# A change to a kernel

A Trainium2 kernel in raw Bass. Each change is traced through the code before it is run; then its result is given, and at the end why.

## The inputs

The reference program's inputs, by name, type and shape:

~~~text
x: float32 [4, 512, 512]
ctx_2048: float32 [4, 1024, 512]
g_xattn: float32 [1]
g_ffn: float32 [1]
L0_xattn_wq: float32 [512, 512]
L0_xattn_bq: float32 [512]
L0_xattn_wkv: float32 [1024, 512]
L0_xattn_bkv: float32 [1024]
L0_xattn_wp: float32 [512, 512]
L0_xattn_bp: float32 [512]
L0_ffn_gate_w: float32 [512, 1536]
L0_ffn_up_w: float32 [512, 1536]
L0_ffn_down_w: float32 [1536, 512]
L0_ffn_gate_scale: float32 [1536]
L0_ffn_up_scale: float32 [1536]
L0_ffn_down_scale: float32 [512]
~~~

## The kernel

This version passes the check below. Parts that the changes do not touch are left out, as marked.

~~~python
from contextlib import ExitStack
import numpy as np
import concourse.bass as bass
from concourse import mybir
ALU = mybir.AluOpType
ACT = mybir.ActivationFunctionType
AX = mybir.AxisListType
F32 = mybir.dt.float32
F16 = mybir.dt.float16
BF16 = mybir.dt.bfloat16
U16 = mybir.dt.uint16
P = 128
B, N, C = 4, 512, 512
M = 1024
H, DH = 16, 32
F = 1536
HG = P // DH
G = H // HG
CT, NT, MT, FT = C // P, N // P, M // P, F // P
SCALE = 1.0 / float(np.sqrt(DH))
# ... lines 21 to 35 stand in the diff
CHAIN_LAST = (["DEN"] + [f"O{t}" for t in range(NT)] + [f"OQT{c}" for c in range(CT)]
              + [f"PROJ{t}" for t in range(NT)] + [f"X2T{c}" for c in range(CT)])
CHAIN = (["V0"] + CHAIN_LAST[0:5] + ["V1", "V2", "V3"] + CHAIN_LAST[5:9] + ["V4"] + CHAIN_LAST[9:13]
         + ["V5", "V6", "V7"] + TURNED + CHAIN_LAST[13:])
WIDE = HI_SEQ + FFN_SEQ
D_SEQ, D_SEQ_LAST = CHAIN + WIDE, CHAIN_LAST + FFN_SEQ
D_BANK = {n: k % 8 for k, n in enumerate(CHAIN)}
D_BANK.update({n: FREE_RING[k % 4] for k, n in enumerate(WIDE)})
D_BANK_LAST = {n: k % 8 for k, n in enumerate(D_SEQ_LAST)}
def quads(g, a=0, b=2 * NT):
    return [("Q", g, i) for i in range(a, b)]
def pairs(g, a=0, b=4 * NT):
# ... lines 48 to 57 stand in the diff
DOWN_LIST = [("S", 1, 0)] + quads(2, 1)
DOWN_STEPS = {f"DOWN{t}": DOWN_LIST[2 * t:2 * t + 2] for t in range(NT)}
# ... lines 60 to 66 stand in the diff
FULLS, FULL_AT, FREE_BEFORE, PREVIOUS = 0, {}, {}, {}
_frees, _before = 0, None
for _b in range(B):
# ... lines 70 to 76 stand in the diff
UNITS = G * MT
P_SLOTS = 8
ADDED, ADDED_LAST = (0, 2, 4, 6), (0, 1, 2, 3, 4, 5)
POOL_ADDS = (G - 1) * len(ADDED) * HG
DVE_ADDS = len(ADDED_LAST) * HG
CTX_CHUNK = 128
CHUNKS = M // CTX_CHUNK
# ... lines 84 to 98 stand in the diff
    return sum(n[0] not in "SX" for n in A_SEQ0[:A_SEQ0.index(name) + 1])
def hi_count(b, name):
    return b * len(HI_SEQ) + (HI_SEQ0 if b == 0 else HI_SEQ).index(name) + 1
def by_dve(name):
    return name[:2] not in ("OQ", "GU", "SX", "XT")
D_FREES = sum(map(by_dve, D_SEQ))
# ... lines 105 to 135 left out
        self.eng, self.sem, self.n = eng, sem, 0
# ... lines 137 to 142 left out
def build(nc, ctxT, x, wq, wkvT, wp, gate_w, up_w, down_w, bqT, bkT, bv, bp, gsT, usT, ds,
          g_x, g_f, out):
    with ExitStack() as ctx:
        def sb(name, shape, dt=F32):
            return ctx.enter_context(nc.sbuf_tensor(name, shape, dt))
        def sem(name):
            return ctx.enter_context(nc.semaphore(name))
        ps = ctx.enter_context(nc.psum_tensor("ps", [P, 8, 512], F32))
        identf = sb("identf", [P, P])
        identb = sb("identb", [P, P], BF16)
        onesf = sb("onesf", [P, P])
# ... lines 154 to 156 left out
        wkv_hi = sb("wkv_hi", [P, CT, 2 * C], F16)
        wkv_lo = sb("wkv_lo", [P, CT, 2 * C], F16)
        wqT = sb("wqT", [P, CT, C], BF16)
        wpT = sb("wpT", [P, CT, C], BF16)
# ... lines 161 to 164 left out
        swp_bc = sb("swp_bc", [P, C])
        bp_bc = sb("bp_bc", [P, C])
        ds_bc = sb("ds_bc", [P, C])
        bq_c = sb("bq_c", [P, CT])
        bk_c = sb("bk_c", [P, CT])
        gs_c = sb("gs_c", [P, FT])
        us_c = sb("us_c", [P, FT])
        g_c = sb("g_c", [P, 2])
        tg_c = sb("tg_c", [P, 2])
# ... lines 174 to 179 stand in the diff
        ctx_hi = sb("ctx_hi", [P, CT, M], F16)
        ctx_lo = sb("ctx_lo", [P, CT, M], F16)
        w_in = acc[:, 0:2, :]
        w_mag = acc[:, 2, :].bitcast(BF16).rearrange("p (s n) -> p s n", s=2)
        xres = sb("xres", [P, NT, C])
        vv = sb("vv", [P, MT, C])
        kst = sb("kst", [P, 2, HG, M], F16)
        qst = sb("qst", [P, 2, HG, N], F16)
        xs = sb("xs", [P, NT, C])
# ... lines 189 to 221 left out
        f2 = r1[:, :, :].rearrange("p a n -> p (a n)").bitcast(F16).rearrange(
            "p (s t n) -> p s t n", s=2, t=FT)
        wst = w_up[:, :, :].rearrange("p c f -> p (c f)").bitcast(F32)[:, 0:CT * C].rearrange("p (t c) -> p t c", t=CT)
        wrows = w_down[:, 0:CT, :].bitcast(BF16)
# ... lines 226 to 231 stand in the diff
        rows_ready, wv_low, xr_ready, x_copied = (
            sem("rows_ready"), sem("wv_low"), sem("xr_ready"), sem("x_copied"))
        pool_setup, dve_setup, act_setup, pe_setup, split_hi, pre_step = (
            sem("pool_setup"), sem("dve_setup"), sem("act_setup"), sem("pe_setup"), sem("split_hi"), sem("pre_step"))
        w_loaded = [sem("w_loaded0"), sem("w_loaded1")]
        rows_set = sem("rows_set")
        w_mask, w_magnitude, w_done, w_step = sem("w_mask"), sem("w_magnitude"), sem("w_done"), sem("w_step")
        ctx_in, ctx_hi_done, ctx_ready = sem("ctx_in"), sem("ctx_hi_done"), sem("ctx_ready")
        xs_in, xn_ready, x_in, x_biased, stored, x_done = (
            sem("xs_in"), sem("xn_ready"), sem("x_in"), sem("x_biased"), sem("stored"), sem("x_done"))
        a_full, a_free, a_hi, qt_ready = sem("a_full"), sem("a_free"), sem("a_hi"), sem("qt_ready")
        dve_step, var_ready, rstd_ready = sem("dve_step"), sem("var_ready"), sem("rstd_ready")
        xq_ready, diag_ready, oy_ready, oq_ready, oqt_copied, x2_ready = (
            sem("xq_ready"), sem("diag_ready"), sem("oy_ready"), sem("oq_ready"), sem("oqt_copied"), sem("x2_ready"))
        stack_in = [sem("stack_in0"), sem("stack_in1")]
        m_full, m_free, cm_ready, crow_ready = sem("m_full"), sem("m_free"), sem("cm_ready"), sem("crow_ready")
        s_full, exp_done, p_used = sem("s_full"), sem("exp_done"), sem("p_used")
        p_pool, p_dve, acc_read = sem("p_pool"), sem("p_dve"), sem("acc_read")
        o_full, o_out, den_out = sem("o_full"), sem("o_out"), sem("den_out")
        d_full, d_free, x2_hi, silu_done, fu_ready, f_hi, f_ready = (
            sem("d_full"), sem("d_free"), sem("x2_hi"), sem("silu_done"), sem("fu_ready"),
            sem("f_hi"), sem("f_ready"))
        def bank(n, rows=P, dt=F32):
            v = ps[0:rows, n, :]
            return v if dt == F32 else v.bitcast(dt)
        w_steps = []
        for src, dst in ((gate_w, w_gate), (up_w, w_up)):
            s = src.rearrange("(c p) f -> p c f", p=P)
            for c in range(CT):
                for k in range(F // WCH):
                    w_steps.append((s[:, c, k * WCH:(k + 1) * WCH], dst[:, c, k * WCH:(k + 1) * WCH]))
        s = down_w.rearrange("(c p) f -> p c f", p=P)
        for c in range(FT):
            w_steps.append((s[:, c, :], w_down[:, c, :]))
        assert len(w_steps) == W_STEPS
        block = ctx.enter_context(nc.Block())
# ... lines 268 to 273 stand in the diff
                sp.dma_start(cst[:, :, cols], ctxT[0].rearrange("(c p) m -> p c m", p=P)[:, :, cols]
                             ).then_inc(c0_in[half], 16)
# ... lines 276 to 286 stand in the diff
                for dst4, src in enumerate(sources):
                    for j in range(HG):
                        sp.dma_start(dst_of[dst4 * DH:(dst4 + 1) * DH, g % 2, j, :],
                                     src[j * DH:(j + 1) * DH, g, :]).then_inc(stack_in[g % 2], 16)
            def shift_row(b, g):
                sp.wait_ge(crow_ready, b * G + g + 1)
                sp.dma_start(qst[96:97, g % 2, :, :], crow[0:HG, g % 2, :]).then_inc(stack_in[g % 2], 16)
            def load_x(b):
                sp.dma_start(xs[:, :, :], x[b].rearrange("(t p) c -> p t c", p=P)).then_inc(xs_in, 16)
            def load_residual(b):
                sp.dma_start(xres[:, :, :], x[b].rearrange("(t p) c -> p t c", p=P)).then_inc(x_in, 16)
            for g in range(2):
                sp.wait_ge(a_free, a_free_count(f"K{2 * g + 1}"))
                stack(kst, (khi, khi, klo), g)
                sp.wait_ge(a_free, a_free_count(f"Q{g}"))
                stack(qst, (qhi, qlo, qhi), g)
            load_residual(0)
            sp.wait_ge(xq_ready, NT)
# ... lines 305 to 307 left out
            for b in range(B):
                for g in range(2, G):
                    sp.wait_ge(s_full, pair_count(b, (g - 1) * MT - 1, HG - 1))
# ... lines 311 to 313 left out
                if b < B - 1:
                    sp.wait_ge(d_free, d_free_count(b, "Q0"))
                    stack(qst, (qhi, qlo, qhi), 0)
                    sp.wait_ge(d_free, d_free_count(b, "K1"))
# ... lines 318 to 331 left out
                if b < B - 1:
                    sp.wait_ge(stored, (b + 1) * NT * 16)
                    load_residual(b + 1)
            sp.wait_ge(stored, B * NT * 16)
        @block.gpsimd
        def _(pool):
# ... lines 338 to 343 left out
            nc.gpsimd.memset(onesf[:, :], 1.0).then_inc(pool_setup, 1)
# ... lines 345 to 360 left out
                pool.wait_ge(ctx_ready, n)
            def inverse_deviation(n):
                pool.wait_ge(var_ready, n)
# ... lines 364 to 374 stand in the diff
                pool.wait_ge(w_magnitude, k + 1)
                nc.gpsimd.tensor_tensor(w_in[:, k % 2, :], w_in[:, k % 2, :], w_mag[:, k % 2, :],
                                        ALU.add).then_inc(w_step, 1)
                pool.wait_ge(w_step, k + 1)
                nc.gpsimd.tensor_tensor(w_steps[k][1], w_in[:, k % 2, :], w_mag[:, k % 2, :],
                                        ALU.subtract).then_inc(w_done, 1)
# ... lines 381 to 394 stand in the diff
                    nc.gpsimd.tensor_tensor(xres[:, t, :], xres[:, t, :], bp_bc[:, :], ALU.add).then_inc(x_biased, 1)
            def chunk(b, c):
# ... lines 397 to 399 left out
            def first_units():
                pool.wait_ge(act_setup, 2)
# ... lines 402 to 411 stand in the diff
                    if k % 2 and done < CHUNKS:
                        chunk(1, done)
# ... lines 414 to 416 left out
            def add_units(b):
                for u in range((G - 1) * MT):
# ... lines 419 to 423 left out
                    elif t == ADDED[0]:
                        pool.wait_ge(acc_read, (b - 1) * (G - 1) + g)
# ... lines 426 to 455 left out
        def _(act):
            act.wait_ge(wk_in, 16)
            for c in range(CT):
                nc.scalar.copy(wkv_hi[:, c, 0:C], wkst[:, c, 0:C]).then_inc(split_hi, 1)
            for half in range(2):
                act.wait_ge(c0_in[half], 16)
# ... lines 462 to 480 stand in the diff
                for c in range(CT):
                    act.wait_ge(full, count_of(f"XT{c}"))
                    nc.scalar.copy(xqT[:, c, :], bank(bank_of(f"XT{c}"), dt=BF16)[:, 0:N]).then_inc(x_copied, 1)
            def q_half(n, ct):
                act.wait_ge(qt_ready, n * CT + ct + 1)
                nc.scalar.activation(qhi[:, ct, :], qt[:, ct % 2, :], ACT.Identity,
                                     bias=bq_c[:, ct:ct + 1]).then_inc(a_hi, 1)
            def k_half(full, count, bank_no, n):
                ct, half = divmod(n, 2)
                act.wait_ge(full, count)
                nc.scalar.activation(khi[:, ct, half * 512:(half + 1) * 512], bank(bank_no),
                                     ACT.Identity, bias=bk_c[:, ct:ct + 1]).then_inc(a_hi, 1)
# ... lines 493 to 515 stand in the diff
                for u in range(UNITS):
                    g, t = divmod(u, MT)
                    if u >= 2:
                        act.wait_ge(p_used, b * UNITS + u - 1)
                    for j in range(0, HG, 2):
                        if u >= 2 and added(b, u - 2):
                            if u - 2 < (G - 1) * MT:
# ... lines 523 to 527 left out
                        nc.scalar.activation(prob[:, s:s + 2, :], ps[:, j:j + 2, :], ACT.Exp,
                                             scale=SCALE).then_inc(exp_done, 1)
# ... lines 530 to 535 stand in the diff
                nc.scalar.activation(table[:, :], zero[:, :], ACT.Silu)
                for t in range(NT):
                    act.wait_ge(oy_ready, b * NT + t + 1)
                    nc.scalar.activation(oq[:, t, :], onrm[:, t, :], ACT.Copy, bias=-ROUND).then_inc(oq_ready, 1)
                for c in range(CT):
                    act.wait_ge(d_full, d_full_count(b, f"OQT{c}"))
                    nc.scalar.copy(oqT[:, c, :], bank(d_bank(b, f"OQT{c}"), dt=BF16)[:, 0:N]).then_inc(oqt_copied, 1)
                if b < B - 1:
                    x_turned(d_full, lambda name: d_full_count(b, name), lambda name: d_bank(b, name))
                for c in range(CT):
                    act.wait_ge(d_full, d_full_count(b, f"X2T{c}"))
                    nc.scalar.copy(x2T[:, 0, c, :], bank(d_bank(b, f"X2T{c}"))).then_inc(x2_hi, 1)
# ... lines 548 to 552 left out
                def f_split(i):
                    if i == 0 and b < B - 1:
                        act.wait_ge(d_free, d_free_count(b, f"Q{CT - 1}"))
                    act.wait_ge(fu_ready, b * FT + i + 1)
                    nc.scalar.copy(f2[:, 0, i, :], fus[:, i % 2, :]).then_inc(f_hi, 1)
                for i in range(FT):
# ... lines 559 to 562 left out
                    nc.scalar.activation(tmp[:, i % 2, :], bank(d_bank(b, name)), ACT.Silu,
                                         scale=gs_c[:, i:i + 1]).then_inc(silu_done, 1)
# ... lines 565 to 568 left out
        def _(dve):
# ... lines 570 to 626 left out
            def scale_diagonals():
                for t in range(NT):
                    nc.vector.tensor_scalar(diag[:, t * P:(t + 1) * P], identf[:, :], sx[:, t:t + 1], None,
                                            ALU.mult).then_inc(diag_ready, 1)
            def x_first():
                for ins in normalised(xs, xs):
                    ins.then_inc(xn_ready, 1)
                yield
                dve.wait_ge(xn_ready, NT)
                whole(scales(xs))
                yield
# ... lines 638 to 644 stand in the diff
                yield from moments(xs, halves)
                yield
                dve.wait_ge(rstd_ready, variance_of_x(n))
# ... lines 648 to 666 left out
            def k_low(b, n, bank_no, free):
                ct, half = divmod(n, 2)
                cols = slice(half * 512, (half + 1) * 512)
                dve.wait_ge(a_hi, hi_count(b, f"K{n}"))
                nc.vector.scalar_tensor_tensor(out=klo[:, ct, cols], in0=bank(bank_no),
                                               scalar=bk_c[:, ct:ct + 1], in1=khi[:, ct, cols],
                                               op0=ALU.add, op1=ALU.subtract).then_inc(free, 1)
            def q_scaled(n, src):
                nc.vector.scalar_tensor_tensor(
                    out=qt[:, n % 2, :], in0=src, scalar=sw_q[:, n:n + 1], in1=sx_bc,
                    op0=ALU.mult, op1=ALU.mult).then_inc(qt_ready, 1)
            def q_low(b, n, free):
                dve.wait_ge(a_hi, hi_count(b, f"Q{n}"))
                nc.vector.scalar_tensor_tensor(out=qlo[:, n, :], in0=qt[:, n % 2, :], scalar=bq_c[:, n:n + 1],
                                               in1=qhi[:, n, :], op0=ALU.add, op1=ALU.subtract).then_inc(free, 1)
# ... lines 682 to 687 stand in the diff
                        nc.vector.tensor_scalar(crow[0:HG, g % 2, :], src, CMAX, -CMAX, ALU.min,
                                                ALU.max).then_inc(crow_ready, 1)
                        continue
                    dve.wait_ge(m_full, FULL_AT[b, s])
                    if kind == "Q":
                        t, half = divmod(i, 2)
                        for k in range(2):
                            nc.vector.tensor_reduce(mx[:, g % 2, t, half, 2 * k:2 * k + 2],
                                                    ps[:, QUAD + 2 * k:QUAD + 2 * k + 2, :], AX.X,
                                                    ALU.max).then_inc(m_free, 1)
                    else:
                        t, half, k = i // 4, i // 2 % 2, i % 2
                        nc.vector.tensor_reduce(mx[:, g % 2, t, half, 2 * k:2 * k + 2], ps[:, PAIR:PAIR + 2, :], AX.X,
                                                ALU.max).then_inc(m_free, 1)
                    if i == {"Q": 2 * NT, "P": 4 * NT}[kind] - 1:
                        dve.wait_ge(m_free, (b * G + g + 1) * REDUCES)
                        nc.vector.tensor_reduce(cm[:, :, :], mx[:, g % 2, :, :, :].rearrange("p t h j -> p t j h"),
                                                AX.X, ALU.max).then_inc(cm_ready, 1)
            dve.wait_ge(split_hi, CT)
            for c in range(CT):
                chain(nc.vector.tensor_tensor(wkv_lo[:, c, 0:C], wkst[:, c, 0:C], wkv_hi[:, c, 0:C], ALU.subtract), False)
            for half in range(2):
                for c in range(CT):
                    dve.wait_ge(split_hi, CT + half * CT + c + 1)
                    cols = slice(half * 512, (half + 1) * 512)
                    chain(nc.vector.tensor_tensor(ctx_lo[:, c, cols], cst[:, c, cols], ctx_hi[:, c, cols],
                                                  ALU.subtract), False)
            dve.wait_ge(xs_in, 16)
            whole(moments(xs))
# ... lines 717 to 735 stand in the diff
                for t in range(CT):
                    chain(nc.vector.tensor_scalar(wdiag[:, t * P:(t + 1) * P], identf[:, :], sw_p[:, t:t + 1], None,
                                                  ALU.mult), False)
                assert setup[0] == DVE_SETUP, setup[0]
            w_next = [0]
            def w_magnitudes():
                k = w_next[0]
                if k == W_STEPS:
                    return
                w_next[0] += 1
                dve.wait_ge(w_loaded[k % 2], 16 * (k // 2 + 1))
                if k >= 2:
                    dve.wait_ge(w_done, k - 1)
                nc.vector.tensor_scalar(w_mag[:, k % 2, :].bitcast(U16),
                                        w_in[:, k % 2, :].bitcast(U16).rearrange("p (n h) -> p n h", h=2)[:, :, 1],
                                        0x7F80, None, ALU.bitwise_and).then_inc(w_mask, 1)
                dve.wait_ge(w_mask, k + 1)
                nc.vector.tensor_scalar(w_mag[:, k % 2, :], w_mag[:, k % 2, :], 2.0 ** -6, 1.5 * 2.0 ** 20,
                                        ALU.max, ALU.mult).then_inc(w_magnitude, 1)
            def v_tile(full, count, bank_no, free, mt):
# ... lines 756 to 787 stand in the diff
                        if t == ADDED_LAST[0]:
                            dve.wait_ge(acc_read, b * (G - 1))
# ... lines 790 to 891 left out
        def _(pe):
            def turn(out, blocks, last=None):
                for k, r in enumerate(blocks):
                    ident = identf if r.dtype == F32 else identb
                    mm = nc.tensor.transpose(out[:, k * P:(k + 1) * P], r, ident[:, :])
# ... lines 897 to 899 left out
            def turn_weights(first_bank):
                for c in range(CT):
                    out = bank(first_bank + c // 2, dt=BF16)[:, (c % 2) * C:(c % 2 + 1) * C]
                    mm = turn(out, [wrows[:, t, c * P:(c + 1) * P] for t in range(CT)])
                mm.then_inc(pe_setup, 1)
            def pair(out, terms, last, between=()):
                between = list(between)
                every = len(terms) // (len(between) + 1)
                for k, (l, r) in enumerate(terms):
                    mm = nc.tensor.matmul(out, l, r, start=(k == 0), stop=(k == len(terms) - 1))
# ... lines 910 to 914 left out
            def v_product(out, mt, last, between=()):
                m = slice(mt * P, (mt + 1) * P)
                pair(out, [t for k in range(CT) for t in (
                    (ctx_hi[:, k, m], wkv_hi[:, k, C:2 * C]), (ctx_lo[:, k, m], wkv_hi[:, k, C:2 * C]),
                    (ctx_hi[:, k, m], wkv_lo[:, k, C:2 * C]))], last, between)
            def k_product(out, n, full, between=(), high_first=False):
                ct, half = divmod(n, 2)
# ... lines 922 to 930 left out
            def scales_product(out, full):
                for t in range(NT):
                    mm = nc.tensor.matmul(out[:, t * P:(t + 1) * P], onesf[:, :],
                                          diag[:, t * P:(t + 1) * P], start=True, stop=True)
                mm.then_inc(full, 1)
            def turn_x(out_bank, n, full):
                turn(bank(out_bank, dt=BF16), [xq[:, t, n * P:(n + 1) * P] for t in range(NT)], full)
            def maxima(b, s):
                kind, g, i = s
                before = PREVIOUS[b, s]
                if before is None:
# ... lines 942 to 952 stand in the diff
                    for t in range(NT):
                        mm = nc.tensor.transpose(out[:, t * P:(t + 1) * P], cm[:, t, :], identf[:, :])
                    mm.then_inc(m_full, 1)
                    return
                if i == 0:
                    pe.wait_ge(a_hi, hi_count(b, f"Q{g}" if b == 0 else f"K{2 * g + 1}"))
                if kind == "Q":
                    t, half = divmod(i, 2)
                    heads, first_bank = range(HG), QUAD
                else:
                    t, half, k = i // 4, i // 2 % 2, i % 2
                    heads, first_bank = range(2 * k, 2 * k + 2), PAIR
                for k, j in enumerate(heads):
                    rows = slice(j * DH, (j + 1) * DH)
                    mm = nc.tensor.matmul(bank(first_bank + k), qhi[rows, g, t * P:(t + 1) * P],
                                          khi[rows, g, half * 512:(half + 1) * 512], start=True, stop=True)
                mm.then_inc(m_full, 1)
            def scores(b, u, j):
                g, t = divmod(u, MT)
                if t == 0 and j == 0:
                    pe.wait_ge(stack_in[g % 2], (b * 2 + g // 2 + 1) * STACK_DMAS * 16)
                if u > 0:
# ... lines 975 to 984 stand in the diff
                mm.then_inc(s_full, 1)
            def values(b, u):
                g, t = divmod(u, MT)
# ... lines 988 to 990 left out
                if t == 0 and g >= 1:
                    pe.wait_ge(o_out, b * G + g)
                for j in range(HG):
                    h = g * HG + j
                    mm = nc.tensor.matmul(ps[j * DH:(j + 1) * DH, O_BANK, :],
                                          vv[:, t, h * DH:(h + 1) * DH], prob[:, (u * HG + j) % P_SLOTS, :],
                                          start=(t == 0), stop=(t == MT - 1))
                if t == MT - 1:
                    mm.then_inc(o_full, 1)
                if added(b, u):
                    mm.then_inc(p_used, 1)
            def sums(b, u):
# ... lines 1003 to 1005 left out
                for j in range(HG):
                    mm = nc.tensor.matmul(ps[j * DH:(j + 1) * DH, DEN_BANK, :], esel[:, g, :],
                                          prob[:, (u * HG + j) % P_SLOTS, :],
                                          start=(u == (0 if b == 0 else 1)), stop=(u == UNITS - 1))
                mm.then_inc(p_used, 1)
            def totals(b, g):
# ... lines 1012 to 1015 left out
                for j in range(HG):
                    mm = nc.tensor.matmul(ps[j * DH:(j + 1) * DH, DEN_BANK, :], esel[:, g, :], acc[:, j, :],
                                          start=False, stop=False)
                if g < G - 1:
                    mm.then_inc(acc_read, 1)
            def a_wait(name):
                same = [n for n in A_SEQ0[:A_SEQ0.index(name)] if A_BANK[n] == A_BANK[name]]
                if same and same[-1] in TURNED:
                    pe.wait_ge(x_copied, copies_count(0, same[-1]))
                elif same:
                    pe.wait_ge(a_free, a_free_count(same[-1]))
            for k, name in enumerate(K_SEQ0):
                if k == 0:
                    pe.wait_ge(split_hi, 2 * CT)
                elif k == CT:
                    pe.wait_ge(dve_setup, 3 * CT)
                a_wait(name)
                k_product(bank(A_BANK[name]), int(name[1:]), a_full,
                          [lambda: pe.wait_ge(dve_setup, 2 * CT), lambda: None] if k == 0 else (), high_first=(k == 0))
                if k == 5:
# ... lines 1036 to 1041 stand in the diff
            pe.wait_ge(xq_ready, NT)
            for n in range(CT):
                a_wait(f"XT{n}")
                turn_x(A_BANK[f"XT{n}"], n, a_full)
            pe.wait_ge(x_copied, X_COPIES)
            pe.wait_ge(dve_setup, DVE_WQ + 1)
# ... lines 1048 to 1084 stand in the diff
                    totals(b, G - 1)
                sums(b, UNITS - 1)
                for name in d_seq(b):
                    out_bank = d_bank(b, name)
                    out = bank(out_bank)
                    kind = name.rstrip("0123456789") if name[:3] != "X2T" else "X2T"
                    n = int(name[len(kind):] or 0)
                    ahead = [lambda s=s: maxima(b + 1, s) for s in AHEAD.get(name, [])] if not last else []
                    before = d_before(b, name)
                    if before is None:
                        pass
                    elif before[:2] == "GU":
                        pe.wait_ge(fu_ready, b * FT + int(before[2:]) // 2 + 1)
                    elif before[:3] == "OQT":
                        pe.wait_ge(oqt_copied, b * CT + int(before[3:]) + 1)
                    elif before in TURNED:
                        pe.wait_ge(x_copied, copies_count(b + 1, before))
                    else:
                        pe.wait_ge(d_free, d_free_count(b, before))
# ... lines 1104 to 1110 left out
                    elif kind == "O":
                        if n == 0:
                            pe.wait_ge(o_out, (b + 1) * G)
# ... lines 1114 to 1149 left out
                    else:
                        for i in range(FT):
# ... lines 1152 to 1157 left out
                            for s in range(2):
                                mm = nc.tensor.matmul(out, f2[:, s, i, n * P:(n + 1) * P], w_down[:, i, :],
# ... lines 1160 to 1195 left out
~~~

## The check

Each version is built for the chip and then run in the instruction-level simulator with its race detector on. The run must end, and the outputs must be finite and agree with the reference within bounds. A version can fail by a data race, a semaphore race, a deadlock, NaN or inf, wrong values, a read of memory that it has not written, or a refusal by the build. The simulator fills memory that was never written with NaN and refuses most reads of bytes that still belong to an earlier tile.

## Change 1, to the kernel above

~~~diff
--- before.py
+++ after.py
@@ -21,15 +21,15 @@
 EPS = 1e-5
 ROUND = 1.5 * 2.0 ** 23
 CMAX = 60000.0
-FREE_RING, HEAD_RING, V_RING = (0, 1, 2, 3), (0, 1, 4, 5), (0, 1)
+FREE_RING, HEAD_RING = (0, 1, 2, 3), (0, 1, 2, 3, 4, 5)
 O_BANK, DEN_BANK, QUAD, PAIR = 4, 5, 4, 6
 K_SEQ0 = [f"K{n}" for n in (0, 2, 4, 6, 1, 3, 5, 7)]
 TURNED = ["SX"] + [f"XT{c}" for c in range(CT)]
-A_SEQ0 = K_SEQ0 + TURNED + [f"Q{c}" for c in range(CT)] + [f"V{m}" for m in range(MT)]
-A_BANK = {}
-for _n in A_SEQ0:
-    _ring = V_RING if _n[0] == "V" else HEAD_RING
-    A_BANK[_n] = _ring[(A_SEQ0.index(_n) - (len(A_SEQ0) - MT if _n[0] == "V" else 0)) % len(_ring)]
+EARLY_V = ["V0", "V1"]
+A_SEQ0 = (K_SEQ0 + EARLY_V + TURNED + [f"Q{c}" for c in range(CT)]
+          + [f"V{m}" for m in range(len(EARLY_V), MT)])
+A_BANK = {n: HEAD_RING[k % 6] for k, n in enumerate(A_SEQ0[:-MT + len(EARLY_V)])}
+A_BANK.update({f"V{m}": FREE_RING[m % 4] for m in range(len(EARLY_V), MT)})
 HI_SEQ = [f"Q{c}" for c in range(CT)] + [f"K{n}" for n in range(8)]
 HI_SEQ0 = [n for n in A_SEQ0 if n[0] in "QK"]
 FFN_SEQ = [f"GU{i}" for i in range(2 * FT)] + [f"DOWN{t}" for t in range(NT)]
@@ -48,10 +48,11 @@
     return [("P", g, i) for i in range(a, b)]
 STEPS0 = {"V2": quads(0, 0, 1), "V3": quads(0, 1, 2), "V4": quads(0, 2, 3), "V5": quads(0, 3, 4),
           "V6": quads(0, 4, 6), "V7": quads(0, 6, 8)}
-LEAD0 = quads(1, 0, 1) + [("S", 0, 0)] + quads(1, 1, 4)
-UNIT_LIST0 = (pairs(1, 8) + pairs(2, 0, 1) + [("S", 1, 0)] + pairs(2, 1) + pairs(3, 0, 1) + [("S", 2, 0)]
-              + pairs(3, 1) + [("S", 3, 0)])
-UNIT_STEPS0 = {u: UNIT_LIST0[2 * u:2 * u + 2] for u in range(G * MT)}
+LEAD0 = [("S", 0, 0)] + quads(1, 0, 2)
+UNIT_LIST0 = (pairs(1, 4) + pairs(2, 0, 1) + [("S", 1, 0)] + pairs(2, 1) + pairs(3, 0, 1) + [("S", 2, 0)]
+              + pairs(3, 1, 4) + [("W", 0, 0)] + pairs(3, 4, 8) + [("W", 1, 0)] + pairs(3, 8) + [("S", 3, 0)])
+_sizes = [2] * 7 + [3, 3] + [2] * 23
+UNIT_STEPS0 = {u: UNIT_LIST0[sum(_sizes[:u]):sum(_sizes[:u + 1])] for u in range(G * MT)}
 K_STEPS = {f"K{n}": [s] for n, s in zip(range(2, 8), quads(0, 0, 6))}
 GU_LIST = quads(0, 6, 8) + quads(1, 0, 1) + [("S", 0, 0)] + quads(1, 1) + quads(2, 0, 1)
 GU_STEPS = {f"GU{2 * i}": [s] for i, s in enumerate(GU_LIST)}
@@ -60,7 +61,7 @@
 UNIT_STEPS = {u: [s] for u, s in enumerate([("S", 2, 0)] + pairs(3), 1)}
 UNIT_STEPS[4 * NT + 3] = [("S", 3, 0)]
 UNIT_LISTS = [UNIT_LIST0] + [[s for u in sorted(UNIT_STEPS) for s in UNIT_STEPS[u]]] * (B - 1)
-AHEAD_UNITS = ((2, 4, 6) + tuple(range(16, 32)), (2, 3, 4) + tuple(range(9, 24)))
+AHEAD_UNITS = ((4, 6, 7) + tuple(range(17, 32)), (2, 3, 4) + tuple(range(9, 24)))
 AHEAD = {**K_STEPS, **GU_STEPS, **DOWN_STEPS}
 STREAM0 = [s for n in A_SEQ0 for s in STEPS0.get(n, [])] + LEAD0 + UNIT_LIST0
 STREAM = [s for n in WIDE for s in AHEAD.get(n, [])] + [s for u in range(G * MT) for s in UNIT_STEPS.get(u, [])]
@@ -70,7 +71,7 @@
     for _s in (STREAM0 if _b == 0 else STREAM):
         FULLS += 1
         FULL_AT[_b, _s], FREE_BEFORE[_b, _s], PREVIOUS[_b, _s] = FULLS, _frees, _before
-        _frees += {"Q": 2, "P": 1, "S": 0}[_s[0]]
+        _frees += {"Q": 2, "P": 1, "S": 0, "W": 0}[_s[0]]
         _before = (_b, _s)
 REDUCES = 4 * NT
 assert _frees == B * G * REDUCES
@@ -84,15 +85,15 @@
 CHUNKS_BY_GATES = (3, 6, 9)
 WCH = 512
 W_STEPS = 3 * (C * F // P // WCH)
-W_QUERIES, W_TILES = (1, 3), (0, 1, 3, 5, 6, 7)
-W_UNITS = ((1,1,1,0,1,1,1,0), (1,1,1,0,1,1,1,0), (1,1,1,0,1,1,1,0), (1,1,1,1,1,1,2,2))
-W_EARLY = 10
-W_VARIANCE = 16
+W_UNITS = ((1,1,1,1,1,1,1,0), (0,0,0,1,0,1,1,1), (1,1,1,1,1,1,1,1), (2,2,2,2,2,2,2,2))
+WP_UNITS = (8, 9, 10, 12)
+W_VARIANCE = 10
 STACK_DMAS = 6 * HG + 1
 X_COPIES = 1 + CT
 DVE_LOW = CT + 2 * CT
 DVE_WQ = DVE_LOW + 14
-DVE_SETUP = DVE_WQ + 1 + 18
+DVE_WP = DVE_WQ + 1
+DVE_SETUP = DVE_WP + 18
 def a_count(name):
     return A_SEQ0.index(name) + 1
 def a_free_count(name):
@@ -174,6 +175,7 @@
         sw_q = sb("sw_q", [P, CT])
         sw_p = sb("sw_p", [P, CT])
         small = sb("small", [P, 64])
+        minus = sb("minus", [P, 64], F16)
         table = sb("table", [P, 1])
         cf = sb("cf", [P, CT, CTX_CHUNK])
         acc = sb("acc", [P, HG, N])
@@ -226,6 +228,7 @@
         wdiag = w_down[:, CT:CT + 2, :].rearrange("p a n -> p (a n)").bitcast(F32)
         wkst = vv[:, :, :].rearrange("p (c a) n -> p c (a n)", c=CT)
         cst = r1[:, 0:8, :].rearrange("p (c a) n -> p c (a n)", c=CT)
+        biases_in, minus_in = sem("biases_in"), sem("minus_in")
         consts_in, wq_in, wp_in, wk_in, wv_in = (
             sem("consts_in"), sem("wq_in"), sem("wp_in"), sem("wk_in"), sem("wv_in"))
         c0_in = [sem("c0_in0"), sem("c0_in1")]
@@ -268,6 +271,8 @@
         @block.sync
         def _(sp):
             wkv_rows = wkvT.rearrange("(c p) o -> p c o", p=P)
+            sp.dma_start(bk_c[:, :], bkT).then_inc(biases_in, 16)
+            sp.dma_start(bq_c[:, :], bqT).then_inc(biases_in, 16)
             sp.dma_start(wkst[:, :, 0:C], wkv_rows[:, :, 0:C]).then_inc(wk_in, 16)
             for half in range(2):
                 cols = slice(half * 512, (half + 1) * 512)
@@ -276,11 +281,14 @@
             sp.dma_start(xs[:, :, :], x[0].rearrange("(t p) c -> p t c", p=P)).then_inc(xs_in, 16)
             sp.dma_start(wst, wq.rearrange("(t p) c -> p t c", p=P)).then_inc(wq_in, 16)
             sp.dma_start(wkst[:, :, C:2 * C], wkv_rows[:, :, C:2 * C]).then_inc(wv_in, 16)
-            for dst, src in ((bk_c[:, :], bkT), (bq_c[:, :], bqT), (gs_c[:, :], gsT), (us_c[:, :], usT),
+            for dst, src in ((gs_c[:, :], gsT), (us_c[:, :], usT),
                              (bv_bc[:, :], bv.partition_broadcast(P)), (bp_bc[:, :], bp.partition_broadcast(P)),
                              (ds_bc[:, :], ds.partition_broadcast(P)),
                              (g_c[:, 0:1], g_x.partition_broadcast(P)), (g_c[:, 1:2], g_f.partition_broadcast(P))):
                 sp.dma_start(dst, src).then_inc(consts_in, 16)
+            sp.wait_ge(rows_set, 1)
+            sp.dma_start(kst[96:97, :, :, :].rearrange("p s j (a n) -> p (s j a) n", n=64), minus[:, :]
+                         ).then_inc(minus_in, 16)
             sp.wait_ge(rows_ready, CT)
             sp.dma_start(wst, wp.rearrange("(t p) c -> p t c", p=P)).then_inc(wp_in, 16)
             def stack(dst_of, sources, g):
@@ -364,11 +372,8 @@
                 nc.gpsimd.tensor_tensor(rstd[:, :], mv[:, :, 1], mhalf[:, :], ALU.pow).then_inc(rstd_ready, 1)
             def w_load(k):
                 pool.dma_start(w_in[:, k % 2, :], w_steps[k][0]).then_inc(w_loaded[k % 2], 16)
+            nc.gpsimd.memset(minus[:, :], -1.0).then_inc(rows_set, 1)
             pool.wait_ge(pool_setup, 7)
-            inverse_deviation(1)
-            pool.wait_ge(rstd_ready, 1)
-            nc.gpsimd.memset(kst[96:97, :, :, :], -1.0).then_inc(rows_set, 1)
-            pool.wait_ge(rows_set, 1)
             for g in range(G):
                 nc.gpsimd.memset(esel[:, g, g:g + 1], 1.0).then_inc(rows_set, 1)
             def round_weights(k):
@@ -381,14 +386,14 @@
                 if k + 2 < W_STEPS:
                     pool.wait_ge(w_done, k + 1)
                     w_load(k + 2)
+            inverse_deviation(1)
             w_load(0)
             w_load(1)
+            pool.wait_ge(dve_setup, DVE_WQ)
             for c in range(CT):
                 pool.wait_ge(split_hi, 3 * CT + c + 1)
                 nc.gpsimd.tensor_tensor(wkv_lo[:, c, C:2 * C], wkst[:, c, C:2 * C], wkv_hi[:, c, C:2 * C],
                                         ALU.subtract).then_inc(wv_low, 1)
-            for k in range(W_EARLY):
-                round_weights(k)
             def residual_bias(b):
                 pool.wait_ge(x_in, (b + 1) * 16)
                 for t in range(NT):
@@ -402,10 +407,10 @@
                 residual_bias(0)
                 pool.wait_ge(a_full, a_count(f"V{MT - 1}"))
                 load_ctx(1, 0)
-                pool.wait_ge(pe_setup, 3)
-                pool.wait_ge(dve_setup, DVE_SETUP)
                 done = 0
-                for k in range(W_EARLY, W_STEPS):
+                for k in range(W_STEPS):
+                    if k == CT * F // P // (WCH // P):
+                        pool.wait_ge(pe_setup, 3)
                     round_weights(k)
                     if k == W_VARIANCE:
                         inverse_deviation(variance_of_x(1))
@@ -462,19 +467,10 @@
                 for c in range(CT):
                     cols = slice(half * 512, (half + 1) * 512)
                     nc.scalar.copy(ctx_hi[:, c, cols], cst[:, c, cols]).then_inc(split_hi, 1)
-            act.wait_ge(wv_in, 16)
-            for c in range(CT):
-                nc.scalar.copy(wkv_hi[:, c, C:2 * C], wkst[:, c, C:2 * C]).then_inc(split_hi, 1)
-            act.wait_ge(consts_in, 9 * 16)
-            nc.scalar.activation(tg_c[:, :], g_c[:, :], ACT.Tanh).then_inc(act_setup, 1)
-            act.wait_ge(act_setup, 1)
-            nc.scalar.activation(bp_bc[:, :], bp_bc[:, :], ACT.Copy, scale=tg_c[:, 0:1]).then_inc(act_setup, 1)
-            nc.scalar.activation(ds_bc[:, :], ds_bc[:, :], ACT.Copy, scale=tg_c[:, 1:2]).then_inc(act_setup, 1)
             def integer_rows(base, tiles=range(CT)):
                 for t in tiles:
                     act.wait_ge(dve_setup, base + 6 + 2 * (t + 1))
                     nc.scalar.activation(wrows[:, t, :], wst[:, t, :], ACT.Copy, bias=-ROUND).then_inc(rows_ready, 1)
-            integer_rows(DVE_LOW)
             def x_turned(full, count_of, bank_of):
                 act.wait_ge(full, count_of("SX"))
                 nc.scalar.copy(sx_bc, bank(bank_of("SX"))).then_inc(x_copied, 1)
@@ -493,23 +489,38 @@
             def first_k_halves(names):
                 for name in names:
                     k_half(a_full, a_count(name), A_BANK[name], int(name[1:]))
-            first_k_halves(K_SEQ0[:5])
+            act.wait_ge(biases_in, 2 * 16)
+            first_k_halves(K_SEQ0[:2])
+            act.wait_ge(wv_in, 16)
+            for c in range(CT):
+                nc.scalar.copy(wkv_hi[:, c, C:2 * C], wkst[:, c, C:2 * C]).then_inc(split_hi, 1)
+            first_k_halves(K_SEQ0[2:4])
+            integer_rows(DVE_LOW)
+            first_k_halves(K_SEQ0[4:6])
             for t in range(NT):
                 act.wait_ge(xr_ready, t + 1)
                 nc.scalar.activation(xq[:, t, :], xs[:, t, :], ACT.Copy, bias=-ROUND).then_inc(xq_ready, 1)
-            first_k_halves(K_SEQ0[5:8])
+            first_k_halves(K_SEQ0[6:8])
             x_turned(a_full, a_count, lambda name: A_BANK[name])
-            act.wait_ge(pe_setup, 1)
             for c in range(CT):
                 q_half(0, c)
-                if c >= 2:
-                    integer_rows(DVE_WQ + 1, range(2 * c - 4, 2 * c - 2))
-            act.wait_ge(pe_setup, 2)
-            for half in range(2):
-                nc.scalar.copy(wpT[:, 2 * half:2 * half + 2, :], bank(2 + half, dt=BF16).rearrange(
-                    "p (c n) -> p c n", c=2)).then_inc(act_setup, 1)
-            act.wait_ge(pe_setup, 3)
-            nc.scalar.activation(swp_bc[:, :], bank(2), ACT.Copy, scale=tg_c[:, 0:1]).then_inc(act_setup, 1)
+            act.wait_ge(consts_in, 7 * 16)
+            nc.scalar.activation(tg_c[:, :], g_c[:, :], ACT.Tanh).then_inc(act_setup, 1)
+            act.wait_ge(act_setup, 1)
+            nc.scalar.activation(bp_bc[:, :], bp_bc[:, :], ACT.Copy, scale=tg_c[:, 0:1]).then_inc(act_setup, 1)
+            nc.scalar.activation(ds_bc[:, :], ds_bc[:, :], ACT.Copy, scale=tg_c[:, 1:2]).then_inc(act_setup, 1)
+            def projection_weights(u):
+                if u in WP_UNITS[2:]:
+                    half = WP_UNITS[2:].index(u)
+                    integer_rows(DVE_WP, range(2 * half, 2 * half + 2))
+                if ("W", 0, 0) in UNIT_STEPS0[u]:
+                    act.wait_ge(pe_setup, 2)
+                    for half in range(2):
+                        nc.scalar.copy(wpT[:, 2 * half:2 * half + 2, :], bank(PAIR + half, dt=BF16).rearrange(
+                            "p (c n) -> p c n", c=2)).then_inc(act_setup, 1)
+                elif ("W", 1, 0) in UNIT_STEPS0[u]:
+                    act.wait_ge(pe_setup, 3)
+                    nc.scalar.activation(swp_bc[:, :], bank(PAIR), ACT.Copy, scale=tg_c[:, 0:1]).then_inc(act_setup, 1)
             act.wait_ge(pool_setup, 3)
             for b in range(B):
                 nc.scalar.activation(table[:, :], zero[:, :], ACT.Exp)
@@ -530,6 +541,8 @@
                     if t == 0 and g > 0:
                         act.wait_ge(o_full, b * G + g)
                         nc.scalar.copy(oT[:, g - 1, :], bank(O_BANK)).then_inc(o_out, 1)
+                    if b == 0:
+                        projection_weights(u)
                 act.wait_ge(p_used, (b + 1) * UNITS)
                 nc.scalar.copy(denT, bank(DEN_BANK)).then_inc(den_out, 1)
                 nc.scalar.copy(oT[:, G - 1, :], bank(O_BANK)).then_inc(o_out, 1)
@@ -638,7 +651,6 @@
                 for ins in raised(xs, range(NT), scaled(xs, range(NT))):
                     ins.then_inc(xr_ready, 1)
                 yield
-                scale_diagonals()
             def x_ahead(n):
                 halves = (range(0, 2), range(2, NT))
                 dve.wait_ge(xs_in, (n + 1) * 16)
@@ -682,6 +694,8 @@
             def maxima(b, steps):
                 for s in steps:
                     kind, g, i = s
+                    if kind == "W":
+                        continue
                     if kind == "S":
                         dve.wait_ge(m_full, FULL_AT[b, s])
                         src = bank(PAIR if s in UNIT_LISTS[b] else QUAD, HG)
@@ -717,19 +731,21 @@
             dve.wait_ge(wq_in, 16)
             whole(quantise_weight(sw_q))
             assert setup[0] == DVE_WQ, setup[0]
+            dve.wait_ge(biases_in, 2 * 16)
+            lows = [int(n[1:]) for n in K_SEQ0]
+            for n in lows[:2]:
+                k_low(0, n, A_BANK[f"K{n}"], a_free)
             dve.wait_ge(rstd_ready, 1)
             dve.wait_ge(pool_setup, 7)
-            dve.wait_ge(consts_in, 9 * 16)
-            lows = [int(n[1:]) for n in K_SEQ0]
-            for _ in x_first():
-                for n in lows[:2]:
-                    k_low(0, n, A_BANK[f"K{n}"], a_free)
-                del lows[:2]
-            for n in lows:
+            for n, _ in zip(lows[2:5], x_first()):
+                k_low(0, n, A_BANK[f"K{n}"], a_free)
+            scale_diagonals()
+            for n in lows[5:7]:
                 k_low(0, n, A_BANK[f"K{n}"], a_free)
             dve.wait_ge(pe_setup, 1)
             chain(nc.vector.tensor_copy(wqT[:, :, :].rearrange("p (a c) n -> p a c n", a=2),
                                         ps[:, 6:8, :].bitcast(BF16).rearrange("p a (c n) -> p a c n", c=2)))
+            k_low(0, lows[7], A_BANK[f"K{lows[7]}"], a_free)
             def projection_weights():
                 dve.wait_ge(wp_in, 16)
                 yield from quantise_weight(sw_p)
@@ -756,32 +772,30 @@
                 dve.wait_ge(full, count)
                 nc.vector.tensor_tensor(vv[:, mt, :], bank(bank_no), bv_bc[:, :], ALU.add).then_inc(free, 1)
             wp_parts = projection_weights()
+            dve.wait_ge(consts_in, 7 * 16)
+            for n in range(len(EARLY_V)):
+                v_tile(a_full, a_count(f"V{n}"), A_BANK[f"V{n}"], a_free, n)
             dve.wait_ge(x_copied, 1)
             for n in range(CT):
                 if n >= 2:
                     dve.wait_ge(a_free, a_free_count(f"Q{n - 2}"))
                 dve.wait_ge(a_full, a_count(f"Q{n}"))
                 q_scaled(n, bank(A_BANK[f"Q{n}"]))
-                next(wp_parts, None)
-                q_low(0, n, a_free)
-                if n in W_QUERIES:
-                    w_magnitudes()
-            for n in range(MT):
+                if n >= 1:
+                    q_low(0, n - 1, a_free)
+            q_low(0, CT - 1, a_free)
+            for n in range(len(EARLY_V), MT):
                 maxima(0, STEPS0.get(f"V{n}", []))
                 v_tile(a_full, a_count(f"V{n}"), A_BANK[f"V{n}"], a_free, n)
-                next(wp_parts, None)
-                if n in W_TILES:
-                    w_magnitudes()
-            for s in LEAD0:
-                maxima(0, [s])
-                if w_next[0] < W_EARLY:
-                    w_magnitudes()
+            maxima(0, LEAD0)
             for b in range(B):
                 last = b == B - 1
                 ahead = x_ahead(b + 1) if not last else None
                 for u in range(UNITS):
                     g, t = divmod(u, MT)
                     maxima(b, (UNIT_STEPS if b else UNIT_STEPS0).get(u, []))
+                    if b == 0 and u in WP_UNITS:
+                        next(wp_parts, None)
                     if not last and u in AHEAD_UNITS[b > 0]:
                         next(ahead, None)
                     if g == G - 1 and added(b, u):
@@ -942,11 +956,24 @@
                     pe.wait_ge(a_free, a_free_count(f"Q{CT - 1}"))
                 elif before[1][0] == "S":
                     pe.wait_ge(crow_ready, before[0] * G + before[1][1] + 1)
+                elif before[1][0] == "W":
+                    pe.wait_ge(act_setup, 5 + before[1][1])
                 else:
                     pe.wait_ge(m_free, FREE_BEFORE[b, s])
                 if s == STREAM[0] and b > 0:
                     pe.wait_ge(x_copied, copies_count(b, f"XT{CT - 1}"))
                     pe.wait_ge(d_free, d_free_count(b - 1, f"X2T{CT - 1}"))
+                if kind == "W" and g == 0:
+                    pe.wait_ge(rows_ready, 2 * CT)
+                    turn_weights(PAIR)
+                    return
+                if kind == "W":
+                    pe.wait_ge(dve_setup, DVE_SETUP)
+                    for t in range(CT):
+                        mm = nc.tensor.matmul(bank(PAIR)[:, t * P:(t + 1) * P], onesf[:, :],
+                                              wdiag[:, t * P:(t + 1) * P], start=True, stop=True)
+                    mm.then_inc(pe_setup, 1)
+                    return
                 if kind == "S":
                     pe.wait_ge(cm_ready, b * G + g + 1)
                     out = bank(PAIR if s in UNIT_LISTS[b] else QUAD, HG)
@@ -975,10 +1002,8 @@
                     pe.wait_ge(exp_done, pair_count(b, u - 1, j))
                 elif b > 0:
                     pe.wait_ge(d_free, d_free_count(b - 1, f"DOWN{j + 1}"))
-                elif j == 0:
+                else:
                     pe.wait_ge(a_free, a_free_count(f"V{MT - 1}"))
-                else:
-                    pe.wait_ge(act_setup, 6)
                 for k in range(2):
                     mm = nc.tensor.matmul(bank(j + k), kst[0:97, g % 2, j + k, t * P:(t + 1) * P],
                                           qst[0:97, g % 2, j + k, :], start=True, stop=True)
@@ -1036,6 +1061,13 @@
                     pe.wait_ge(pool_setup, 7)
                     pe.wait_ge(rows_ready, CT)
                     turn_weights(6)
+            def first_v(n):
+                name = f"V{n}"
+                a_wait(name)
+                v_product(bank(A_BANK[name]), n, a_full, [lambda s=s: maxima(0, s) for s in STEPS0.get(name, [])])
+            pe.wait_ge(wv_low, CT)
+            for n in range(len(EARLY_V)):
+                first_v(n)
             pe.wait_ge(diag_ready, NT)
             a_wait("SX")
             scales_product(bank(A_BANK["SX"]), a_full)
@@ -1048,37 +1080,27 @@
             for n in range(CT):
                 a_wait(f"Q{n}")
                 q_product(bank(A_BANK[f"Q{n}"]), n, a_full)
-            for n in range(MT):
-                name = f"V{n}"
-                if n == 0:
-                    pe.wait_ge(wv_low, CT)
-                a_wait(name)
-                v_product(bank(A_BANK[name]), n, a_full, [lambda s=s: maxima(0, s) for s in STEPS0.get(name, [])])
-                if n == 2:
-                    pe.wait_ge(rows_ready, 2 * CT)
-                    turn_weights(2)
-                elif n == 4:
-                    pe.wait_ge(dve_setup, DVE_SETUP)
-                    pe.wait_ge(act_setup, 5)
-                    for t in range(CT):
-                        mm = nc.tensor.matmul(bank(2)[:, t * P:(t + 1) * P], onesf[:, :],
-                                              wdiag[:, t * P:(t + 1) * P], start=True, stop=True)
-                    mm.then_inc(pe_setup, 1)
+            for n in range(len(EARLY_V), MT):
+                first_v(n)
             for s in LEAD0:
                 maxima(0, s)
             pe.wait_ge(rows_set, 1 + G)
+            pe.wait_ge(minus_in, 16)
             for b in range(B):
                 last = b == B - 1
                 for u in range(UNITS):
                     g, t = divmod(u, MT)
                     scores(b, u, 0)
                     scores(b, u, 2)
+                    beside = list((UNIT_STEPS if b else UNIT_STEPS0).get(u, []))
+                    if len(beside) > 1:
+                        maxima(b, beside.pop(0))
                     if u >= 1:
                         values(b, u - 1)
                         sums(b, u - 1)
                     if b > 0 and t == 0 and g > 0:
                         totals(b, g - 1)
-                    for s in (UNIT_STEPS if b else UNIT_STEPS0).get(u, []):
+                    for s in beside:
                         maxima(b, s)
                 values(b, UNITS - 1)
                 if b > 0:
~~~

### Trace

1. Hunks in order.
- Rings: V0 and V1 move ahead of SX; HEAD_RING gets six banks, later V tiles use banks 0-3.
- Step lists: LEAD0 is shorter; UNIT_LIST0 gains ("W",0,0) and ("W",1,0); `_sizes` cuts it into units. AHEAD_UNITS moves.
- The `_frees` table gets a "W" entry of 0.
- W_UNITS, WP_UNITS, W_VARIANCE and DVE_WP change.
- New: buffer `minus`, semaphores `biases_in` and `minus_in`.
- SP: biases load first, and a DMA fills row 96 of kst.
- Pool: memset of `minus`; variance moves; all weight rounds run in first_units.
- ACT: K halves, wv split, integer rows and constants are reordered; wp work moves into the units.
- DVE: reordered likewise; maxima skips "W".
- PE: V0/V1 come early, "W" steps run inside maxima, and the score waits change.

2. Banks. By index, K takes 0,1,2,3,4,5,0,1; V0 2, V1 3, SX 4, XT0 5, XT1 0, XT2 1, XT3 2, Q0 3, Q1 4, Q2 5, Q3 0. Then V2 2, V3 3, V4 0, V5 1, V6 2, V7 3. Each has `a_wait(name)` on the last user of its bank. The DVE frees in the order K×8, V0, V1, Q0-Q3, V2-V7, which is A_SEQ0 without S and X, so the a_free counts agree. The first quad takes banks 4-7 and waits `a_free_count(f"Q{CT - 1}")`, which covers Q1 in 4 and Q2 in 5; banks 6 and 7 were copied before `DVE_WQ + 1`.

3. Do V0 and V1 overwrite staging data? wkst lies over vv, so vv tile 1 covers the c=0 wv rows that Pool reads. PE has `pe.wait_ge(wv_low, CT)` before V0, and v_tile waits a_full, so Pool's reads finish first. bv_bc is covered by `dve.wait_ge(consts_in, 7 * 16)`; seven DMAs remain in that list.

4. Row 96. `minus` holds 128×64 = 8192 F16 values, and kst row 96 holds 2·4·1024 = 8192. The memset increments rows_set, SP waits for 1, and PE waits `minus_in` 16 before its first score. The later esel increments come from the same Pool queue, which the Trainium skill's PSUM page calls strict FIFO. Pool reaches that memset before any DVE dependency, so SP is not held up by it.

5. Early order, checked for a cycle. ACT does K0 and K2, then wv, K4, K6, the integer rows (DVE_WQ reached without ACT's later work), K1, K3, xq, K5, K7. The DVE does K0 and K2 after quantising, then zips three x_first parts with K4, K6, K1. zip takes from `lows[2:5]` first, so it stops after three yields with `raised` issued. K3 and K5 follow, then pe_setup 1 and K7. PE's turn of wq needs rows_ready 4, which ACT gives after K6, already in PSUM by then. No cycle here.

6. Unit list. Sizes: pairs(1,4) 12, pairs(2,0,1) 1, S1 1, pairs(2,1) 15, pairs(3,0,1) 1, S2 1, pairs(3,1,4) 3, so W0 has index 34. Four pairs follow at 35-38, W1 is 39, then eight pairs and S3: 49 entries. Units 0-6 take 0-13, unit 7 takes 14-16, unit 8 takes 17-19, and unit 9 starts at 20. W0 is therefore the first step of unit 16 and W1 the second of unit 18.

7. Who increments what for a W step? PE's W0 branch is `turn_weights(PAIR)` then `return`, and turn_weights ends in `mm.then_inc(pe_setup, 1)`. W1 likewise ends in `mm.then_inc(pe_setup, 1)` and `return`. Neither increments m_full; only the S, Q and P paths contain `mm.then_inc(m_full, 1)`.

8. Does the table of m_full targets know this? The loop runs over every entry of STREAM0, and its first line is unconditional: `FULLS += 1`, followed by `FULL_AT[_b, _s], ... = FULLS, ...`. Only `_frees` was given a zero for "W". So FULLS counts W0 although the semaphore never receives that increment.

9. By numbers. The V tiles carry 1+1+1+1+2+2 = 8 steps and LEAD0 has 3. Pair ("P",3,4) at index 35 is stream entry 8+3+36 = 47, so FULL_AT is 47. Real m_full increments up to and including it: 46. Before W0 the two agree: index 33 has FULL_AT 45, and 45 increments have come.

10. Does a later step deliver the missing increment? The DVE stands at `dve.wait_ge(m_full, FULL_AT[b, s])` with 47. PE's next step is index 36, ("P",3,5). Its `before` is a P, so it waits `pe.wait_ge(m_free, FREE_BEFORE[b, s])`. That value is 10 quads × 2 = 20, plus the pairs among indices 0-35: 36 less S1, S2, W0 = 33, in all 53. The DVE has freed 52, since the 53rd is the reduce of index 35, behind its own wait. PE waits for the DVE and the DVE for PE. Both queues are in order, so neither can pass its wait.

11. Could W0 itself be unreachable? It waits `rows_ready` 2·CT, which needs wp_parts from the DVE at units 8, 9 and 10; part of that generator is left out. If it failed, PE would stall as well.

12. Weight rounds. W_UNITS sums to 7+4+8+16 = 35 while W_STEPS is 36; the previous scheme had ten early calls plus 28. The call site is left out, so whether a remaining step is drained cannot be seen. If it is not, Pool's last `w_magnitude` wait also hangs, but only later. The k=12 wait on pe_setup 3 needs W1 at unit 18, past the stall already found.

13. Other accesses. swp and wpT are read from banks 6 and 7 after pe_setup 3 and 2, and the next pair waits `act_setup` 5 or 6. ACT's increments are tanh 1, bp 2, ds 3, wpT 4 and 5, swp 6, so these agree. khi is written earlier than before, but it must outlive f2's writes in r1, since the next batch's maxima read it during the GU steps; it cannot lie over cst.

14. Weighing. The m_full count is one too high from W0 on, on every schedule, and the interlock with m_free closes it into a cycle in unit 16 of the first batch. The short W_UNITS sum is uncertain and later. No race or uninitialised read was found before it. The forecast is a deadlock between PE and DVE.

Verdict before the run: it deadlocks (chance of passing: 4 in 100).

### Result

The version deadlocked.

~~~text
DeadlockException: Deadlock detected!
simulate(): machine quiescent with 12 timeline(s) still parked — deadlock:
  Core 0: PE waits for DVE, DVE waits for PE.
  Core 0: PE is stuck at I-5472 (Matmult, kernel.py:994): m_free (Sem151) is 52 and must be >= 53. DVE I-3139 (TensorReduce, kernel.py:714) would add 1, but DVE is stuck at it; 203 more instructions would add to it.
  Core 0: DVE is stuck at I-3139 (TensorReduce, kernel.py:714): m_full (Sem150) is 46 and must be >= 47. PE I-5473 (Matmult, kernel.py:994) would add 1, but comes 1 instruction after I-5472, where PE is stuck; 143 more instructions would add to it.
  Core 0: ACT is stuck at I-1669 (EventSemaphore, just before kernel.py:539): p_used (Sem156) is 16 and must be >= 17. PE I-5483 (Matmult, kernel.py:1032) would add 1, but comes 10 instructions after I-5472, where PE is stuck; 111 more instructions would add to it.
  Core 0: PL is stuck at I-696 (TensorTensor, kernel.py:381): w_magnitude (Sem123) is 11 and must be >= 12. DVE I-3144 (TensorScalarPtr, kernel.py:769) would add 1, but
~~~

## Trying a fix

Steps 8 to 10 found it: `FULLS += 1` counts W0, which increments only pe_setup. Hence DVE asks m_full 47 with 46 posted, while PE asks m_free 53 with 52. The repair leaves W out and adds the magnitude that step 12 finds missing: 35 against 36.

~~~diff
--- before.py
+++ after.py
@@ -70,5 +70,5 @@
 for _b in range(B):
     for _s in (STREAM0 if _b == 0 else STREAM):
-        FULLS += 1
+        FULLS += _s[0] != "W"
         FULL_AT[_b, _s], FREE_BEFORE[_b, _s], PREVIOUS[_b, _s] = FULLS, _frees, _before
         _frees += {"Q": 2, "P": 1, "S": 0, "W": 0}[_s[0]]
@@ -86,5 +86,5 @@
 WCH = 512
 W_STEPS = 3 * (C * F // P // WCH)
-W_UNITS = ((1,1,1,1,1,1,1,0), (0,0,0,1,0,1,1,1), (1,1,1,1,1,1,1,1), (2,2,2,2,2,2,2,2))
+W_UNITS = ((1,1,1,1,1,1,1,0), (0,0,0,1,0,1,1,1), (1,1,1,1,1,1,1,1), (2,2,2,2,2,2,2,3))
 WP_UNITS = (8, 9, 10, 12)
 W_VARIANCE = 10
~~~

Every m_full target now equals the increments PE has posted, after W0 and after W1, while PREVIOUS keeps both W steps for the bank waits. The extra call makes 36 magnitudes and returns harmlessly if left-out code already drains them. Left open are the number of yields in wp_parts, on which DVE_SETUP and W1 rest, and any race after unit 16, where the first run never came. A pass is likelier than not. Chance of passing: 77 in 100.

The patched version passed the check.

The run confirms that both hunks together pass; no chip ran the patched version. The `FULLS` line cures the miscount and adds no order. No run tested the `W_UNITS` hunk alone, and it guesses at a left-out call site. "after unit 16, where the first run never came" is false for PE: its stuck step, list index 36, opens unit 17, after that unit's scores. No part of the change is given up.

## Why change 1 failed

The rule comes from the code: `FULL_AT` is a running count of m_full increments, so every entry it counts must bring one. In the passing kernel `FULLS += 1` was harmless, since every entry then had an m_full increment. A chip would most likely hang too (not run): these are ordinary waits, DVE's queue is in order, and the Trainium skill's page on debugging hangs lists an unsatisfiable set of semaphore waits as a cause.

The trace in hindsight. Steps 7 to 10 decided it. Step 14 slips twice. "One too high from W0 on" holds only up to W1, which makes it two. And "in unit 16" is not exact: by step 6's own sizes, index 36 opens unit 17, so PE stands in unit 17 and only DVE in unit 16.

Step 11's doubt is settled: the increments posted include that of ("P", 3, 4), which follows W0 on PE, so W0 ran. Step 12's sum of 35 against 36 is right. The w_magnitude count of 11 in the message agrees with one entry of `W_UNITS` per unit, 7 + 4 over units 0 to 15, but whether left-out code drains a remaining step stays open. The patched version sums to 36. Step 13's remark that khi cannot lie over cst rests on left-out lines.

To carry over. When a new kind of entry joins a list from which semaphore targets are counted, check for each counter built from that list that the entry's branch performs the increment being counted, or is left out of that count.
